# A change to a kernel

A Trainium2 kernel in Tile for eight cores. Each change is traced through the code before it is run; then its result is given, and at the end why.

## The inputs

From the reference program:

~~~python
kernel_name = 'mk_adaln_ffn_d2_seqx_r4_4645cf'
~~~

The reference program's inputs, by name, type and shape, before any split over the cores:

~~~text
x: bfloat16 [16, 256, 256]
cond_1024: bfloat16 [16, 256]
L0_cond_weight_matrix: bfloat16 [512, 256]
L0_cond_W_proj: bfloat16 [256, 256]
L0_cond_b_proj: bfloat16 [256]
L0_ffn_w_gate: bfloat16 [768, 256]
L0_ffn_w_up: bfloat16 [768, 256]
L0_ffn_w_down: bfloat16 [256, 768]
L1_cond_W_z: bfloat16 [256, 256]
L1_cond_U_z: bfloat16 [256, 256]
L1_cond_C_z: bfloat16 [256, 256]
L1_cond_b_z: bfloat16 [256]
L1_cond_W_r: bfloat16 [256, 256]
L1_cond_U_r: bfloat16 [256, 256]
L1_cond_C_r: bfloat16 [256, 256]
L1_cond_b_r: bfloat16 [256]
L1_cond_W: bfloat16 [256, 256]
L1_cond_U: bfloat16 [256, 256]
L1_cond_C: bfloat16 [256, 256]
L1_cond_b: bfloat16 [256]
L1_ffn_gate_w: bfloat16 [256, 8]
L1_ffn_c_fc: bfloat16 [8, 256, 1024]
L1_ffn_fc_bias: bfloat16 [8, 1, 1024]
L1_ffn_c_proj: bfloat16 [8, 1024, 256]
L1_ffn_proj_bias: bfloat16 [8, 1, 256]
~~~

## The kernel

This version passes the check below.

~~~python
import numpy as np
from concourse import mybir, bass_isa
import concourse.bass as bass
from concourse.masks import make_identity, make_upper_triangular
F32 = mybir.dt.float32
BF = mybir.dt.bfloat16
I16 = mybir.dt.int16
U16 = mybir.dt.uint16
U32 = mybir.dt.uint32
I32 = mybir.dt.int32
A = mybir.AluOpType
AF = mybir.ActivationFunctionType
X = mybir.AxisListType.X
ALL = [list(range(8))]
N_SCAN = 6
TOL = 2.0 ** -6
def input_shard_spec():
    ax = ("core_a", "core_b", "hbm")
    return {
        "x": (ax, None, None),
        "cond_1024": (ax, None),
        "L0_ffn_w_gate": (ax, None),
        "L0_ffn_w_up": (ax, None),
        "L0_ffn_w_down": (ax, None),
    }
def kernel(tc, ins, outs):
    nc = tc.nc
    V, S, G, T, SY = nc.vector, nc.scalar, nc.gpsimd, nc.tensor, nc.sync
    out = outs[0]
    def allgather(dst, src):
        with tc.collective(replica_groups=ALL, shared_outs=[dst], sems=1) as cc:
            inc = cc.remote_dma_broadcast_einops(dst, src, remote_sem=cc.sems[0], repeat="R p f -> S p R f")
            cc.wait_inc(cc.sems[0], inc, acquire=[dst])
    with tc.sbuf_pool(name="const", bufs=1) as cp:
        warm = cp.tile([128, 1], F32, name="warm")
        V.memset(warm[:], 0.0)
        S.activation(warm[:], warm[:], AF.Erf)
        xin = cp.tile([128, 4, 256], BF, name="xin")
        SY.dma_start(out=xin[:], in_=ins["x"][:, :, :].rearrange("b (h p) d -> p (b h) d", p=128))
        wproj = cp.tile([128, 2, 256], BF, name="wproj")
        S.dma_start(out=wproj[:], in_=ins["L0_cond_W_proj"][:, :].rearrange("(k p) c -> p k c", p=128))
        cond = cp.tile([2, 256], BF, name="cond")
        SY.dma_start(out=cond[:], in_=ins["cond_1024"][:, :])
        wcond = cp.tile([128, 4, 256], BF, name="wcond")
        S.dma_start(out=wcond[:], in_=ins["L0_cond_weight_matrix"][:, :].rearrange("(k p) c -> p k c", p=128))
        brow = cp.tile([1, 4, 256], BF, name="brow")
        SY.dma_start(out=brow[:, 0, :], in_=ins["L0_cond_b_proj"][:].unsqueeze(0))
        wgu = cp.tile([96, 2, 256], BF, name="wgu")
        SY.dma_start(out=wgu[:, 0, :], in_=ins["L0_ffn_w_gate"][:, :])
        SY.dma_start(out=wgu[:, 1, :], in_=ins["L0_ffn_w_up"][:, :])
        for i, n in enumerate(("L1_cond_b_z", "L1_cond_b_r", "L1_cond_b")):
            SY.dma_start(out=brow[:, 1 + i, :], in_=ins[n][:].unsqueeze(0))
        wdn = cp.tile([96, 256], BF, name="wdn")
        SY.dma_start(out=wdn[:], in_=ins["L0_ffn_w_down"][:, :].rearrange("h (t c) -> (h t) c", t=3))
        cw = cp.tile([128, 3, 2, 256], BF, name="cw")
        xw = cp.tile([128, 3, 2, 256], BF, name="xw")
        uw = cp.tile([128, 3, 2, 256], BF, name="uw")
        for i, s in enumerate(("_z", "_r", "")):
            for t, n in ((cw, "C"), (xw, "W"), (uw, "U")):
                SY.dma_start(out=t[:, i], in_=ins["L1_cond_" + n + s][:, :].rearrange("(k p) c -> p k c", p=128))
        gwb = cp.tile([128, 2, 8], BF, name="gwb")
        SY.dma_start(out=gwb[:], in_=ins["L1_ffn_gate_w"][:, :].rearrange("(k p) c -> p k c", p=128))
        fbrow = cp.tile([64, 128], BF, name="fbrow")
        SY.dma_start(out=fbrow[:], in_=ins["L1_ffn_fc_bias"][:, :, :].rearrange("e o (h p) -> (e o h) p", p=128))
        pbrow = cp.tile([8, 256], BF, name="pbrow")
        SY.dma_start(out=pbrow[:], in_=ins["L1_ffn_proj_bias"][:, :, :].rearrange("e o d -> (e o) d"))
        ltab = nc.inline_tensor(np.tril(np.ones((8, 8), np.float32), -1), name="rank_lt")
        lt = cp.tile([128, 8], F32, name="lt")
        pid = SY.partition_id()
        SY.dma_start(out=lt[:], in_=ltab[bass.ds(pid, 1), :].partition_broadcast(128))
        ident = cp.tile([128, 128], BF, name="ident")
        make_identity(nc, ident[:])
        identf = cp.tile([128, 128], F32, name="identf")
        make_identity(nc, identf[:])
        triu = cp.tile([128, 128], BF, name="triu")
        make_upper_triangular(nc, triu[:], val=1.0, diag=False)
        ones = cp.tile([128, 128], BF, name="ones")
        V.memset(ones[:], 1.0)
        iota8 = cp.tile([128, 8], F32, name="iota8")
        G.iota(iota8[:], [[1, 8]], base=0, channel_multiplier=0, allow_small_or_imprecise_dtypes=True)
        onesf = cp.tile([2, 128], F32, name="onesf")
        V.memset(onesf[:], 1.0)
        def global_max(pp, m, k, nm):
            ev = cp.tile([128, 8, k], F32, name=nm + "_e")
            allgather(ev[:], m)
            lm = cp.tile([128, k], F32, name=nm + "_l")
            V.tensor_reduce(lm[:], ev[:].rearrange("p r f -> p f r"), X, A.max)
            tp = pp.tile([128, 256], F32, name=nm + "_t", tag="gm", bufs=1)
            T.transpose(tp[0:k, 0:128], lm[:], identf[:])
            cm = cp.tile([k, 1], F32, name=nm + "_c")
            V.tensor_reduce(cm[:], tp[0:k, 0:128], X, A.max)
            if k > 1:
                dg = cp.tile([k, k], F32, name=nm + "_d")
                V.tensor_scalar(dg[:], identf[0:k, 0:k], cm[:], None, A.mult)
            else:
                dg = cm
            T.matmul(tp[:, 128 : 128 + k], onesf[0:k, :], dg[:], start=True, stop=True)
            return tp[:, 128 : 128 + k]
        def scales(g, k, nm):
            s = cp.tile([128, k], F32, name=nm + "_s")
            V.tensor_scalar(s[:], g, 1.0 / 32767.0, 1e-12, A.mult, A.max)
            r = cp.tile([128, k], F32, name=nm + "_r")
            V.reciprocal(r[:], s[:])
            return s, r
        def dequant(w, P, nb, nm):
            w3 = w.rearrange("p (n b) -> p n b", b=32)
            am = cp.tile([P, nb], F32, name=nm + "am")
            V.tensor_reduce(am[:], w3, X, A.max, apply_absolute_value=True)
            V.tensor_scalar(am[:], am[:], 1.0 / 7.0, 1e-12, A.mult, A.max)
            rs = cp.tile([P, nb], F32, name=nm + "rs")
            V.reciprocal(rs[:], am[:])
            q = cp.tile([P, nb, 32], F32, name=nm + "q")
            V.tensor_tensor(q[:], w3, rs[:].unsqueeze(2).broadcast_to([P, nb, 32]), A.mult)
            qi = cp.tile([P, nb, 32], I16, name=nm + "qi")
            V.tensor_scalar(qi[:], q[:], 7.0, -8.0, A.min, A.max)
            qb = cp.tile([P, nb, 32], BF, name=nm + "qb")
            V.tensor_tensor(qb[:], qi[:], am[:].unsqueeze(2).broadcast_to([P, nb, 32]), A.mult)
            return qb[:].rearrange("p n b -> p (n b)")
        Ob = cp.tile([128, 6, 512], BF, name="Ob")
        x1T = cp.tile([128, 2, 512], BF, name="x1T")
        with tc.sbuf_pool(name="l0", bufs=1) as lp, tc.psum_pool(name="l0ps", bufs=1) as pp:
            qgu = dequant(wgu[:].rearrange("p a b -> p (a b)"), 96, 16, "gu")
            tps = pp.tile([128, 4, 96], BF, name="tps", tag="tr", bufs=2)
            for j in range(4):
                T.transpose(tps[:, j, :], qgu[:, j * 128 : (j + 1) * 128], ident[0:96, 0:96])
            send1 = lp.tile([128, 384], BF, name="send1")
            V.tensor_copy(send1[:].rearrange("p (i g) -> p g i", g=4), tps[:])
            gath1 = lp.tile([128, 8, 384], BF, name="gath1")
            allgather(gath1[:], send1[:])
            xtp = pp.tile([128, 2, 512], BF, name="xtp", tag="tr", bufs=2)
            for k in range(2):
                for t in range(4):
                    T.transpose(xtp[:, k, t * 128 : (t + 1) * 128], xin[:, t, k * 128 : (k + 1) * 128], ident[:])
            xT = lp.tile([128, 2, 512], BF, name="xT")
            S.activation(xT[:], xtp[:], AF.Copy)
            sm = pp.tile([128, 64], F32, name="sm")
            for k in range(2):
                T.matmul(sm[:, 2 * k : 2 * k + 2], cond[:, k * 128 : (k + 1) * 128], ident[0:2, 0:2], start=True, stop=True)
            for k in range(2):
                T.matmul(sm[:, 8 + k : 9 + k], brow[:, 0, k * 128 : (k + 1) * 128], ident[0:1, 0:1], start=True, stop=True)
            condT = cp.tile([128, 2, 2], BF, name="condT")
            V.tensor_copy(condT[:], sm[:, 0:4].rearrange("p (k b) -> p k b", k=2))
            bias = cp.tile([128, 2, 1], F32, name="bias")
            V.tensor_copy(bias[:], sm[:, 8:10].unsqueeze(2))
            for c in range(2):
                for k in range(2):
                    T.matmul(sm[:, 16 + 2 * c : 18 + 2 * c], wproj[:, k, c * 128 : (c + 1) * 128], condT[:, k, :], start=k == 0, stop=k == 1)
            u0 = cp.tile([128, 2, 2], F32, name="u0")
            V.tensor_tensor(u0[:], sm[:, 16:20].rearrange("p (c b) -> p c b", c=2), bias[:, :, 0:1].broadcast_to([128, 2, 2]), A.add)
            ue = cp.tile([128, 2, 2], F32, name="ue")
            S.activation(ue[:], u0[:], AF.Erf, scale=float(1.0 / np.sqrt(2.0)))
            V.tensor_scalar(ue[:], ue[:], 1.0, 0.5, A.add, A.mult)
            uT = cp.tile([128, 2, 2], BF, name="uT")
            V.tensor_tensor(uT[:], ue[:], u0[:], A.mult)
            for c in range(2):
                for k in range(2):
                    T.matmul(sm[:, 24 + 2 * c : 26 + 2 * c], wcond[:, k, c * 128 : (c + 1) * 128], uT[:, k, :], start=k == 0, stop=k == 1)
            uW = cp.tile([128, 2, 2], F32, name="uW")
            V.tensor_copy(uW[:], sm[:, 24:28].rearrange("p (c b) -> p c b", c=2))
            lg = [pp.tile([128, 512], F32, name="lg%d" % c, tag="gu", bufs=4) for c in range(2)]
            for c in range(2):
                for k in range(2):
                    T.matmul(lg[c][:], wcond[:, 2 + k, c * 128 : (c + 1) * 128], xT[:, k, :], start=k == 0, stop=k == 1)
            lgs = lp.tile([128, 2, 2, 256], F32, name="lgs")
            for c in range(2):
                for b in range(2):
                    S.activation(lgs[:, c, b, :], lg[c][:, b * 256 : (b + 1) * 256], AF.Identity, bias=uW[:, c, b : b + 1])
            lgf = lgs[:].rearrange("p c b t -> p (c b t)")
            mx = cp.tile([128, 1], F32, name="mx")
            V.tensor_reduce(mx[:], lgf, X, A.max, apply_absolute_value=True)
            gx = global_max(pp, mx[:], 1, "gx")
            sx, rx = scales(gx, 1, "sx")
            xi = lp.tile([128, 1024], I16, name="xi")
            V.tensor_scalar(xi[:], lgf, rx[:], None, A.mult)
            xq = lp.tile([128, 2, 512], BF, name="xq")
            V.tensor_scalar(xq[:].rearrange("p a b -> p (a b)"), xi[:], sx[:], None, A.mult)
            condP = cp.tile([128, 2, 34], BF, name="condP")
            G.memset(condP[:], 0.0)
            sel = cp.tile([1, 34], BF, name="sel")
            G.memset(sel[:], 0.0)
            for o in (0, 32):
                G.tensor_copy(condP[:, :, o : o + 2], condT[:])
                G.memset(sel[:, o : o + 2], 1.0)
            vhl = cp.tile([34, 3, 256], BF, name="vhl")
            vhi = cp.tile([34, 3, 256], BF, name="vhi")
            for g in range(3):
                vps = pp.tile([34, 256], F32, name="vps", tag="tr", bufs=2)
                for k in range(2):
                    T.matmul(vps[:], condP[:, k, :], cw[:, g, k, :], start=k == 0, stop=False)
                T.matmul(vps[:], sel[:], brow[:, 1 + g, :], start=False, stop=True)
                V.tensor_copy(vhi[:, g], vps[:])
                V.tensor_copy(vhl[0:32, g], vhi[0:32, g])
                V.tensor_tensor(vhl[32:34, g], vps[32:34, :], vhi[32:34, g], A.subtract)
            bsel = cp.tile([34, 2, 256], BF, name="bsel")
            G.memset(bsel[:], 0.0)
            for o in (0, 32):
                G.tensor_copy(bsel[o : o + 2], ident[o : o + 2, o : o + 2].unsqueeze(2).broadcast_to([2, 2, 256]))
            uwn = cp.tile([128, 2, 2, 256], BF, name="uwn")
            G.tensor_scalar(uwn[:].rearrange("p a b c -> p (a b c)"), uw[:, 1:3].rearrange("p a b c -> p (a b c)"), -1.0, 0.0, A.mult, A.add)
            g1v = gath1[:].rearrange("p r (i g) -> p (r i) g", g=4)
            Gs = lp.tile([128, 6, 512], F32, name="Gs")
            Us = lp.tile([128, 6, 512], F32, name="Us")
            mgu = cp.tile([128, 2, 6], F32, name="mgu")
            for m in range(6):
                for w, dst in ((0, Gs), (1, Us)):
                    ps = pp.tile([128, 512], F32, name="ps_%d" % w, tag="gu", bufs=4)
                    for k in range(2):
                        lhs = g1v[:, m * 128 : (m + 1) * 128, 2 * w + k]
                        T.matmul(ps[:], lhs, xq[:, k, :], start=k == 0, stop=k == 1)
                    S.activation(dst[:, m, :], ps[:], AF.Copy)
                    V.tensor_reduce(mgu[:, w, m : m + 1], dst[:, m, :], X, A.max, apply_absolute_value=True)
            mgu2 = cp.tile([128, 2], F32, name="mgu2")
            V.tensor_reduce(mgu2[:], mgu[:], X, A.max)
            ggu = global_max(pp, mgu2[:], 2, "ggu")
            sgu, rgu = scales(ggu, 2, "sgu")
            qd = dequant(wdn[:], 96, 8, "dn")
            tpd = pp.tile([128, 2, 96], BF, name="tpd", tag="tr", bufs=2)
            for c in range(2):
                T.transpose(tpd[:, c, :], qd[:, c * 128 : (c + 1) * 128], ident[0:96, 0:96])
            send2 = lp.tile([128, 192], BF, name="send2")
            for c in range(2):
                V.tensor_copy(send2[:].rearrange("p (h t c) -> p c h t", t=3, c=2)[:, c], tpd[:, c, :].rearrange("p (h t) -> p h t", t=3))
            gath2 = cp.tile([128, 8, 192], BF, name="gath2")
            allgather(gath2[:], send2[:])
            g2v = gath2[:].rearrange("p r (h m) -> p (r h) m", m=6)
            G16 = lp.tile([128, 6, 512], I16, name="G16")
            U16t = lp.tile([128, 6, 512], I16, name="U16t")
            sig = lp.tile([128, 6, 512], F32, name="sig")
            S16 = lp.tile([128, 6, 512], U16, name="S16")
            P = Gs
            mp = cp.tile([128, 6], F32, name="mp")
            for m in range(6):
                if m == 0:
                    V.tensor_scalar(G16[:, m], Gs[:, m], rgu[:, 0:1], None, A.mult)
                else:
                    G.tensor_scalar(G16[:, m], Gs[:, m], rgu[:, 0:1], 0.0, A.mult, A.add)
                S.activation(sig[:, m], G16[:, m], AF.Sigmoid, scale=sgu[:, 0:1])
                S.activation(S16[:, m], sig[:, m], AF.Copy, scale=65536.0)
                V.tensor_tensor(P[:, m], G16[:, m], S16[:, m], A.mult)
                V.tensor_reduce(mp[:, m : m + 1], P[:, m], X, A.max, apply_absolute_value=True)
            for m in range(6):
                G.tensor_scalar(U16t[:, m], Us[:, m], rgu[:, 1:2], 0.0, A.mult, A.add)
            mp2 = cp.tile([128, 1], F32, name="mp2")
            V.tensor_reduce(mp2[:], mp[:], X, A.max)
            k1 = cp.tile([128, 1], F32, name="k1")
            V.tensor_scalar(k1[:], sgu[:, 0:1], 1.0 / 65536.0, None, A.mult)
            mp3 = cp.tile([128, 1], F32, name="mp3")
            V.tensor_tensor(mp3[:], mp2[:], k1[:], A.mult)
            gp = global_max(pp, mp3[:], 1, "gp")
            sgs, rgs = scales(gp, 1, "sgs")
            k2 = cp.tile([128, 1], F32, name="k2")
            V.tensor_tensor(k2[:], k1[:], rgs[:], A.mult)
            GS16 = lp.tile([128, 6, 512], I16, name="GS16")
            O = sig
            mo = cp.tile([128, 6], F32, name="mo")
            for m in range(6):
                if m == 0:
                    V.tensor_scalar(GS16[:, m], P[:, m], k2[:], None, A.mult)
                else:
                    S.activation(GS16[:, m], P[:, m], AF.Copy, scale=k2[:])
                V.tensor_tensor(O[:, m], GS16[:, m], U16t[:, m], A.mult)
                V.tensor_reduce(mo[:, m : m + 1], O[:, m], X, A.max, apply_absolute_value=True)
            mo2 = cp.tile([128, 1], F32, name="mo2")
            V.tensor_reduce(mo2[:], mo[:], X, A.max)
            k3 = cp.tile([128, 1], F32, name="k3")
            V.tensor_tensor(k3[:], sgs[:], sgu[:, 1:2], A.mult)
            mo3 = cp.tile([128, 1], F32, name="mo3")
            V.tensor_tensor(mo3[:], mo2[:], k3[:], A.mult)
            go = global_max(pp, mo3[:], 1, "go")
            so, ro = scales(go, 1, "so")
            k4 = cp.tile([128, 1], F32, name="k4")
            V.tensor_tensor(k4[:], k3[:], ro[:], A.mult)
            O16 = G16
            for m in range(6):
                late = V.tensor_scalar(O16[:, m], O[:, m], k4[:], None, A.mult)
                if m in (0, 3):
                    S.activation(Ob[:, m], O16[:, m], AF.Copy, scale=so[:])
                elif m in (1, 4):
                    G.tensor_scalar(Ob[:, m], O16[:, m], so[:], 0.0, A.mult, A.add)
                else:
                    V.tensor_scalar(Ob[:, m], O16[:, m], so[:], None, A.mult)
            dps = [pp.tile([128, 512], F32, name="psd%d" % c, tag="gu", bufs=4) for c in range(2)]
            for m in range(6):
                for c in range(2):
                    T.matmul(dps[c][:], g2v[:, c * 128 : (c + 1) * 128, m], Ob[:, m], start=m == 0, stop=m == 5)
            for c in range(2):
                V.tensor_tensor(x1T[:, c, :], dps[c][:], xT[:, c, :], A.add)
        fc = cp.tile([128, 8, 2, 1024], BF, name="fc")
        pj = cp.tile([128, 8, 8, 256], BF, name="pj")
        for e in range(8):
            d1 = SY.dma_start(out=fc[:, e], in_=ins["L1_ffn_c_fc"][e].rearrange("(k p) h -> p k h", p=128))
            d2 = SY.dma_start(out=pj[:, e], in_=ins["L1_ffn_c_proj"][e].rearrange("(k p) d -> p k d", p=128))
            for d in (d1, d2):
                tc.add_manual_dep(d.ins, late.ins.name, mybir.DependencyInfo(mybir.DependencyClass.Sync, mybir.DependencyReason.DATA), reason="keep the DMA engines free for the exchanges")
        hf = [cp.tile([128, 2, 258], F32, name="hf%d" % b) for b in range(2)]
        with tc.sbuf_pool(name="gru", bufs=1) as gp_, tc.psum_pool(name="grups", bufs=1) as pp:
            st = []
            for b in range(2):
                d = {}
                for nm in ("z", "r", "h"):
                    d["p" + nm] = pp.tile([128, 2, 256], F32, name="p%s%d" % (nm, b))
                for sfx, dt in (("b", BF), ("f", F32)):
                    d["Z" + sfx] = gp_.tile([128, 2, 258], dt, name="Z%s%d" % (sfx, b))
                    G.memset(d["Z" + sfx][:], 1.0)
                    d["HH" + sfx] = gp_.tile([128, 2, 258], dt, name="HH%s%d" % (sfx, b))
                    G.memset(d["HH" + sfx][:], 0.0)
                st.append(d)
            dmax = gp_.tile([128, 2], F32, name="dmax")
            def wsl(w, g, k, c):
                return w[:, g, k, c * 128 : (c + 1) * 128]
            def inputs_of(b, g, ps):
                for c in range(2):
                    T.matmul(ps[:, c, :], vhl[:, g, c * 128 : (c + 1) * 128], bsel[:, b, :], start=c == 0, stop=False, skip_group_check=True)
                for k in range(2):
                    for c in range(2):
                        T.matmul(ps[:, c, :], wsl(xw, g, k, c), x1T[:, k, b * 256 : (b + 1) * 256], start=False, stop=False, skip_group_check=True)
            def add(w, g, ps, mv):
                for k in range(2):
                    for c in range(2):
                        T.matmul(ps[:, c, :], wsl(w, g, k, c), mv[:, k, 0:256], start=False, stop=True, skip_group_check=True)
            def flat(t):
                return t[:].rearrange("p c t -> p (c t)")
            def recur(b, Z, HH, dt, hn):
                av = gp_.tile([128, 516], F32, name="av%d" % b, tag="av%d" % b, bufs=2)
                G.tensor_scalar(av[:], flat(Z), -1.0, 1.0, A.mult, A.add)
                S.activation(HH[:, :, 1:257], st[b]["ph"][:], AF.Tanh)
                cv = gp_.tile([128, 516], dt, name="cv%d" % b, tag="cv%d%s" % (b, "f" if dt == F32 else "b"), bufs=2)
                V.tensor_tensor(cv[:], flat(Z), flat(HH), A.mult)
                V.tensor_tensor_scan(flat(hn), av[:], cv[:], 0.0, A.mult, A.add)
            hprev = [None, None]
            delta = [None, None]
            for it in range(N_SCAN):
                last = it == N_SCAN - 1
                sfx, dt = ("f", F32) if last else ("b", BF)
                for b in range(2):
                    d = st[b]
                    hb = hprev[b]
                    Z, HH = d["Z" + sfx], d["HH" + sfx]
                    if it == 0:
                        inputs_of(b, 0, d["pz"])
                        S.activation(Z[:, :, 1:257], d["pz"][:], AF.Sigmoid)
                        inputs_of(b, 2, d["ph"])
                    else:
                        add(uw, 1, d["pr"], hb)
                        r = gp_.tile([128, 2, 256], BF, name="r%d" % b, tag="r%d" % b, bufs=2)
                        S.activation(r[:], d["pr"][:], AF.Sigmoid)
                        rh = gp_.tile([128, 2, 256], BF, name="rh%d" % b, tag="rh%d" % b, bufs=2)
                        V.tensor_tensor(rh[:], r[:], hb[:, :, 0:256], A.mult)
                        add(uw, 0, d["pz"], delta[b])
                        S.activation(Z[:, :, 1:257], d["pz"][:], AF.Sigmoid)
                        add(uw, 2, d["ph"], rh)
                    hn = hf[b] if last else gp_.tile([128, 2, 258], BF, name="hn%d" % b, tag="hn%d" % b, bufs=2)
                    recur(b, Z, HH, dt, hn)
                    if it == 0:
                        inputs_of(b, 1, d["pr"])
                        delta[b] = hn
                    elif not last:
                        add(uwn, 0, d["pr"], hb)
                        add(uwn, 1, d["ph"], rh)
                        dn = gp_.tile([128, 2, 258], BF, name="dn%d" % b, tag="dn%d" % b, bufs=2)
                        V.tensor_tensor(dn[:], hn[:], hb[:], A.subtract)
                        delta[b] = dn
                        if it == N_SCAN - 2:
                            V.tensor_reduce(dmax[:, b : b + 1], flat(dn), X, A.max, apply_absolute_value=True)
                    hprev[b] = hn
            over = gp_.tile([128, 2], BF, name="over")
            V.tensor_scalar(over[:], dmax[:], TOL, None, A.is_gt)
            ops = pp.tile([1, 2], F32, name="ops")
            T.matmul(ops[:], ones[:, 0:1], over[:], start=True, stop=True)
            flag = gp_.tile([1, 1], I32, name="flag")
            V.tensor_reduce(flag[:], ops[:], X, A.max)
            go_on = nc.values_load(flag[0:1, 0:1], min_val=0, max_val=128)
            with tc.If(go_on > 0):
                with tc.For_i(0, 256):
                    for b in range(2):
                        d = st[b]
                        hq = gp_.tile([128, 2, 258], BF, name="hq%d" % b)
                        V.tensor_copy(hq[:], hf[b][:])
                        inputs_of(b, 1, d["pr"])
                        add(uw, 1, d["pr"], hq)
                        r = gp_.tile([128, 2, 256], BF, name="fr%d" % b)
                        S.activation(r[:], d["pr"][:], AF.Sigmoid)
                        rh = gp_.tile([128, 2, 256], BF, name="frh%d" % b)
                        V.tensor_tensor(rh[:], r[:], hq[:, :, 0:256], A.mult)
                        inputs_of(b, 0, d["pz"])
                        add(uw, 0, d["pz"], hq)
                        S.activation(d["Zf"][:, :, 1:257], d["pz"][:], AF.Sigmoid)
                        inputs_of(b, 2, d["ph"])
                        add(uw, 2, d["ph"], rh)
                        recur(b, d["Zf"], d["HHf"], F32, hf[b])
        Hf = hf
        g2v = gath2[:].rearrange("p r (h m) -> p (r h) m", m=6)
        acc = cp.tile([128, 4, 256], F32, name="acc")
        hTb = cp.tile([128, 2, 512], BF, name="hTb")
        for b in range(2):
            V.tensor_copy(hTb[:, :, b * 256 : (b + 1) * 256], Hf[b][:, :, 1:257])
        with tc.sbuf_pool(name="rt", bufs=1) as rp:
            with tc.psum_pool(name="rps", bufs=1) as pp:
                gwf = rp.tile([128, 2, 8], F32, name="gwf")
                V.tensor_copy(gwf[:], gwb[:])
                lps = pp.tile([128, 4, 8], F32, name="lps")
                for t in range(4):
                    for k in range(2):
                        T.matmul(lps[:, t, :], Hf[t // 2][:, k, 1 + (t % 2) * 128 : 129 + (t % 2) * 128], gwf[:, k, :], start=k == 0, stop=k == 1)
                lgt = rp.tile([128, 4, 8], F32, name="lgt")
                V.tensor_copy(lgt[:], lps[:])
                m8 = rp.tile([128, 4, 8], F32, name="m8")
                i8 = rp.tile([128, 4, 8], U32, name="i8")
                for t in range(4):
                    V.max(m8[:, t, :], lgt[:, t, :])
                    V.max_index(i8[:, t, :], m8[:, t, :], lgt[:, t, :])
                i8f = rp.tile([128, 4, 2], F32, name="i8f")
                V.tensor_copy(i8f[:], i8[:, :, 0:2])
                oh = rp.tile([128, 4, 2, 8], BF, name="oh")
                for k in range(2):
                    V.tensor_tensor(oh[:, :, k, :], i8f[:, :, k : k + 1].broadcast_to([128, 4, 8]), iota8[:].unsqueeze(1).broadcast_to([128, 4, 8]), A.is_equal)
                dl = rp.tile([128, 4], F32, name="dl")
                V.tensor_tensor(dl[:], m8[:, :, 0], m8[:, :, 1], A.subtract)
                pr = rp.tile([128, 4, 2], F32, name="pr")
                S.activation(pr[:, :, 0], dl[:], AF.Sigmoid)
                S.activation(pr[:, :, 1], dl[:], AF.Sigmoid, scale=-1.0)
                rank = pp.tile([128, 4, 16], F32, name="rank")
                tot = pp.tile([128, 16], F32, name="tot")
                oh3 = oh[:].rearrange("p t k e -> p t (k e)")
                for t in range(4):
                    T.matmul(tot[:], ones[:], oh3[:, t, :], start=t == 0, stop=t == 3)
                cnt = rp.tile([128, 16], F32, name="cnt")
                V.tensor_copy(cnt[:], tot[:])
                cev = rp.tile([128, 8, 16], F32, name="cev")
                allgather(cev[:], cnt[:])
                for t in range(4):
                    T.matmul(rank[:, t, :], triu[:], oh3[:, t, :], start=True, stop=t == 0)
                    for t2 in range(t):
                        T.matmul(rank[:, t, :], ones[:], oh3[:, t2, :], start=False, stop=t2 == t - 1)
                ranks = rp.tile([128, 4, 16], F32, name="ranks")
                V.tensor_copy(ranks[:], rank[:])
                lo = rp.tile([128, 8, 16], F32, name="lo")
                V.tensor_tensor(lo[:], cev[:], lt[:].unsqueeze(2).broadcast_to([128, 8, 16]), A.mult)
                off = rp.tile([128, 16], F32, name="off")
                V.tensor_reduce(off[:], lo[:].rearrange("p r f -> p f r"), X, A.add)
                t1 = rp.tile([128, 8], F32, name="t1")
                V.tensor_reduce(t1[:], cev[:, :, 0:8].rearrange("p r f -> p f r"), X, A.add)
                V.tensor_tensor(off[:, 8:16], off[:, 8:16], t1[:], A.add)
                V.tensor_tensor(ranks[:], ranks[:], off[:].unsqueeze(1).broadcast_to([128, 4, 16]), A.add)
                keep = rp.tile([128, 4, 16], F32, name="keep")
                V.tensor_scalar(keep[:], ranks[:], 1279.5, None, A.is_lt)
                V.tensor_tensor(keep[:], keep[:], oh3, A.mult)
                keep4 = keep[:].rearrange("p t (k e) -> p t k e", k=2)
                for k in range(2):
                    V.tensor_tensor(keep4[:, :, k, :], keep4[:, :, k, :], pr[:, :, k : k + 1].broadcast_to([128, 4, 8]), A.mult)
                wt = rp.tile([128, 4, 8], F32, name="wt")
                V.tensor_tensor(wt[:], keep4[:, :, 0, :], keep4[:, :, 1, :], A.add)
                wtb = rp.tile([128, 4, 8], BF, name="wtb")
                V.tensor_copy(wtb[:], wt[:])
                wtp = pp.tile([8, 512], BF, name="wtp")
                for t in range(4):
                    T.transpose(wtp[:, t * 128 : (t + 1) * 128], wtb[:, t, :], ident[:])
                wT = rp.tile([8, 512], BF, name="wT")
                V.tensor_copy(wT[:], wtp[:])
                fbp = pp.tile([128, 64], F32, name="fbp")
                T.matmul(fbp[:], fbrow[:], ident[0:64, 0:64], start=True, stop=True)
                fb = rp.tile([128, 64], F32, name="fb")
                V.tensor_copy(fb[:], fbp[:])
            with tc.psum_pool(name="eps", bufs=1) as pp:
                for t in range(4):
                    ps = pp.tile([128, 256], F32, name="po%d" % (t % 4), tag="po", bufs=4)
                    for m in range(6):
                        T.matmul(ps[:], Ob[:, m, t * 128 : (t + 1) * 128], g2v[:, :, m], start=m == 0, stop=False)
                    T.matmul(ps[:], wT[:, t * 128 : (t + 1) * 128], pbrow[:], start=False, stop=True)
                    V.tensor_tensor(acc[:, t, :], ps[:], xin[:, t, :], A.add)
                ob = [rp.tile([128, 256], BF, name="ob%d" % t) for t in range(4)]
                oe = [rp.tile([128, 8, 256], BF, name="oe%d" % t) for t in range(4)]
                ov = out[:, :, :].rearrange("(r b) (h p) d -> p r (b h) d", r=8, p=128)
                def send(ts):
                    with tc.collective(replica_groups=ALL, shared_outs=[oe[t][:] for t in ts], sems=len(ts)) as cc:
                        incs = [cc.remote_dma_broadcast_einops(oe[t][:], ob[t][:], remote_sem=cc.sems[i], repeat="R p f -> S p R f") for i, t in enumerate(ts)]
                        for i, t in enumerate(ts):
                            cc.wait_inc(cc.sems[i], incs[i], acquire=[oe[t][:]])
                    for t in ts:
                        SY.dma_start(out=ov[:, :, t, :], in_=oe[t][:])
                for half in range(2):
                    cols = slice(half * 256, half * 256 + 256)
                    for e in range(8):
                        g = rp.tile([128, 8, 256], BF, name="g", tag="g", bufs=2)
                        for h in range(8):
                            ps = pp.tile([128, 256], F32, name="pf", tag="pf", bufs=4)
                            for k in range(2):
                                T.matmul(ps[:], fc[:, e, k, h * 128 : (h + 1) * 128], hTb[:, k, cols], start=k == 0, stop=k == 1)
                            S.activation(g[:, h, :], ps[:], AF.Gelu, bias=fb[:, e * 8 + h : e * 8 + h + 1])
                        for tt in range(2):
                            t = half * 2 + tt
                            ps = pp.tile([128, 256], F32, name="po", tag="po", bufs=4)
                            for h in range(8):
                                T.matmul(ps[:], g[:, h, tt * 128 : (tt + 1) * 128], pj[:, e, h, :], start=h == 0, stop=h == 7)
                            dst = ob[t][:] if e == 7 else acc[:, t, :]
                            V.scalar_tensor_tensor(dst, ps[:], wt[:, t, e : e + 1], acc[:, t, :], A.mult, A.add)
                    send([half * 2, half * 2 + 1])
~~~

## The check

Each version is built for the chip and then run in the instruction-level simulator with its race detector on. The run must end, and the outputs must be finite and agree with the reference within bounds. A version can fail by a data race, a semaphore race, a deadlock, NaN or inf, wrong values, a read of memory that it has not written, or a refusal by the build. The simulator fills memory that was never written with NaN and refuses most reads of bytes that still belong to an earlier tile. Tile gives a tile its slot at its first write; tiles of one tag take their slots in the order in which the code first writes them, while other ready work may be reordered; a deadlock over slots is found when the kernel is built.

## Change 1, to the kernel above

~~~diff
--- before.py
+++ after.py
@@ -78,8 +78,15 @@
         V.memset(ones[:], 1.0)
         iota8 = cp.tile([128, 8], F32, name="iota8")
         G.iota(iota8[:], [[1, 8]], base=0, channel_multiplier=0, allow_small_or_imprecise_dtypes=True)
-        onesf = cp.tile([2, 128], F32, name="onesf")
-        V.memset(onesf[:], 1.0)
+        st = []
+        for s_ in range(4):
+            d = {}
+            for sfx, dt in (("b", BF), ("f", F32)):
+                d["Z" + sfx] = cp.tile([128, 2, 130], dt, name="Z%s%d" % (sfx, s_))
+                G.memset(d["Z" + sfx][:], 1.0)
+                d["HH" + sfx] = cp.tile([128, 2, 130], dt, name="HH%s%d" % (sfx, s_))
+                G.memset(d["HH" + sfx][:], 0.0)
+            st.append(d)
         def global_max(pp, m, k, nm):
             ev = cp.tile([128, 8, k], F32, name=nm + "_e")
             allgather(ev[:], m)
@@ -89,12 +96,7 @@
             T.transpose(tp[0:k, 0:128], lm[:], identf[:])
             cm = cp.tile([k, 1], F32, name=nm + "_c")
             V.tensor_reduce(cm[:], tp[0:k, 0:128], X, A.max)
-            if k > 1:
-                dg = cp.tile([k, k], F32, name=nm + "_d")
-                V.tensor_scalar(dg[:], identf[0:k, 0:k], cm[:], None, A.mult)
-            else:
-                dg = cm
-            T.matmul(tp[:, 128 : 128 + k], onesf[0:k, :], dg[:], start=True, stop=True)
+            T.transpose(tp[:, 128 : 128 + k], cm[:].broadcast_to([k, 128]), identf[0:k, 0:k])
             return tp[:, 128 : 128 + k]
         def scales(g, k, nm):
             s = cp.tile([128, k], F32, name=nm + "_s")
@@ -119,6 +121,17 @@
         Ob = cp.tile([128, 6, 512], BF, name="Ob")
         x1T = cp.tile([128, 2, 512], BF, name="x1T")
         with tc.sbuf_pool(name="l0", bufs=1) as lp, tc.psum_pool(name="l0ps", bufs=1) as pp:
+            xtp = pp.tile([128, 2, 512], BF, name="xtp", tag="tr", bufs=2)
+            for k in range(2):
+                for t in range(4):
+                    T.transpose(xtp[:, k, t * 128 : (t + 1) * 128], xin[:, t, k * 128 : (k + 1) * 128], ident[:])
+            xT = lp.tile([128, 2, 512], BF, name="xT")
+            S.activation(xT[:], xtp[:], AF.Copy)
+            sm = pp.tile([128, 64], F32, name="sm")
+            for k in range(2):
+                T.matmul(sm[:, 2 * k : 2 * k + 2], cond[:, k * 128 : (k + 1) * 128], ident[0:2, 0:2], start=True, stop=True)
+            for k in range(2):
+                T.matmul(sm[:, 8 + k : 9 + k], brow[:, 0, k * 128 : (k + 1) * 128], ident[0:1, 0:1], start=True, stop=True)
             qgu = dequant(wgu[:].rearrange("p a b -> p (a b)"), 96, 16, "gu")
             tps = pp.tile([128, 4, 96], BF, name="tps", tag="tr", bufs=2)
             for j in range(4):
@@ -127,17 +140,6 @@
             V.tensor_copy(send1[:].rearrange("p (i g) -> p g i", g=4), tps[:])
             gath1 = lp.tile([128, 8, 384], BF, name="gath1")
             allgather(gath1[:], send1[:])
-            xtp = pp.tile([128, 2, 512], BF, name="xtp", tag="tr", bufs=2)
-            for k in range(2):
-                for t in range(4):
-                    T.transpose(xtp[:, k, t * 128 : (t + 1) * 128], xin[:, t, k * 128 : (k + 1) * 128], ident[:])
-            xT = lp.tile([128, 2, 512], BF, name="xT")
-            S.activation(xT[:], xtp[:], AF.Copy)
-            sm = pp.tile([128, 64], F32, name="sm")
-            for k in range(2):
-                T.matmul(sm[:, 2 * k : 2 * k + 2], cond[:, k * 128 : (k + 1) * 128], ident[0:2, 0:2], start=True, stop=True)
-            for k in range(2):
-                T.matmul(sm[:, 8 + k : 9 + k], brow[:, 0, k * 128 : (k + 1) * 128], ident[0:1, 0:1], start=True, stop=True)
             condT = cp.tile([128, 2, 2], BF, name="condT")
             V.tensor_copy(condT[:], sm[:, 0:4].rearrange("p (k b) -> p k b", k=2))
             bias = cp.tile([128, 2, 1], F32, name="bias")
@@ -166,37 +168,17 @@
                 for b in range(2):
                     S.activation(lgs[:, c, b, :], lg[c][:, b * 256 : (b + 1) * 256], AF.Identity, bias=uW[:, c, b : b + 1])
             lgf = lgs[:].rearrange("p c b t -> p (c b t)")
+            mx2 = cp.tile([128, 2], F32, name="mx2")
+            for c in range(2):
+                V.tensor_reduce(mx2[:, c : c + 1], lgs[:, c].rearrange("p b t -> p (b t)"), X, A.max, apply_absolute_value=True)
             mx = cp.tile([128, 1], F32, name="mx")
-            V.tensor_reduce(mx[:], lgf, X, A.max, apply_absolute_value=True)
+            V.tensor_reduce(mx[:], mx2[:], X, A.max)
             gx = global_max(pp, mx[:], 1, "gx")
             sx, rx = scales(gx, 1, "sx")
             xi = lp.tile([128, 1024], I16, name="xi")
             V.tensor_scalar(xi[:], lgf, rx[:], None, A.mult)
             xq = lp.tile([128, 2, 512], BF, name="xq")
             V.tensor_scalar(xq[:].rearrange("p a b -> p (a b)"), xi[:], sx[:], None, A.mult)
-            condP = cp.tile([128, 2, 34], BF, name="condP")
-            G.memset(condP[:], 0.0)
-            sel = cp.tile([1, 34], BF, name="sel")
-            G.memset(sel[:], 0.0)
-            for o in (0, 32):
-                G.tensor_copy(condP[:, :, o : o + 2], condT[:])
-                G.memset(sel[:, o : o + 2], 1.0)
-            vhl = cp.tile([34, 3, 256], BF, name="vhl")
-            vhi = cp.tile([34, 3, 256], BF, name="vhi")
-            for g in range(3):
-                vps = pp.tile([34, 256], F32, name="vps", tag="tr", bufs=2)
-                for k in range(2):
-                    T.matmul(vps[:], condP[:, k, :], cw[:, g, k, :], start=k == 0, stop=False)
-                T.matmul(vps[:], sel[:], brow[:, 1 + g, :], start=False, stop=True)
-                V.tensor_copy(vhi[:, g], vps[:])
-                V.tensor_copy(vhl[0:32, g], vhi[0:32, g])
-                V.tensor_tensor(vhl[32:34, g], vps[32:34, :], vhi[32:34, g], A.subtract)
-            bsel = cp.tile([34, 2, 256], BF, name="bsel")
-            G.memset(bsel[:], 0.0)
-            for o in (0, 32):
-                G.tensor_copy(bsel[o : o + 2], ident[o : o + 2, o : o + 2].unsqueeze(2).broadcast_to([2, 2, 256]))
-            uwn = cp.tile([128, 2, 2, 256], BF, name="uwn")
-            G.tensor_scalar(uwn[:].rearrange("p a b c -> p (a b c)"), uw[:, 1:3].rearrange("p a b c -> p (a b c)"), -1.0, 0.0, A.mult, A.add)
             g1v = gath1[:].rearrange("p r (i g) -> p (r i) g", g=4)
             Gs = lp.tile([128, 6, 512], F32, name="Gs")
             Us = lp.tile([128, 6, 512], F32, name="Us")
@@ -213,6 +195,29 @@
             V.tensor_reduce(mgu2[:], mgu[:], X, A.max)
             ggu = global_max(pp, mgu2[:], 2, "ggu")
             sgu, rgu = scales(ggu, 2, "sgu")
+            condP = cp.tile([128, 2, 34], BF, name="condP")
+            G.memset(condP[:], 0.0)
+            sel = cp.tile([1, 34], BF, name="sel")
+            G.memset(sel[:], 0.0)
+            for o in (0, 32):
+                G.tensor_copy(condP[:, :, o : o + 2], condT[:])
+                G.memset(sel[:, o : o + 2], 1.0)
+            vhl = cp.tile([34, 3, 256], BF, name="vhl")
+            vhi = cp.tile([34, 3, 256], BF, name="vhi")
+            for g in range(3):
+                vps = pp.tile([34, 256], F32, name="vps", tag="tr", bufs=2)
+                for k in range(2):
+                    T.matmul(vps[:], condP[:, k, :], cw[:, g, k, :], start=k == 0, stop=False)
+                T.matmul(vps[:], sel[:], brow[:, 1 + g, :], start=False, stop=True)
+                V.tensor_copy(vhi[:, g], vps[:])
+                V.tensor_copy(vhl[0:32, g], vhi[0:32, g])
+                V.tensor_tensor(vhl[32:34, g], vps[32:34, :], vhi[32:34, g], A.subtract)
+            bsel = cp.tile([34, 2, 256], BF, name="bsel")
+            G.memset(bsel[:], 0.0)
+            for o in (0, 32):
+                G.tensor_copy(bsel[o : o + 2], ident[o : o + 2, o : o + 2].unsqueeze(2).broadcast_to([2, 2, 256]))
+            uwn = cp.tile([128, 2, 2, 256], BF, name="uwn")
+            G.tensor_scalar(uwn[:].rearrange("p a b c -> p (a b c)"), uw[:, 1:3].rearrange("p a b c -> p (a b c)"), -1.0, 0.0, A.mult, A.add)
             qd = dequant(wdn[:], 96, 8, "dn")
             tpd = pp.tile([128, 2, 96], BF, name="tpd", tag="tr", bufs=2)
             for c in range(2):
@@ -235,7 +240,10 @@
                 else:
                     G.tensor_scalar(G16[:, m], Gs[:, m], rgu[:, 0:1], 0.0, A.mult, A.add)
                 S.activation(sig[:, m], G16[:, m], AF.Sigmoid, scale=sgu[:, 0:1])
-                S.activation(S16[:, m], sig[:, m], AF.Copy, scale=65536.0)
+                if m in (2, 5):
+                    V.tensor_scalar(S16[:, m], sig[:, m], 65536.0, None, A.mult)
+                else:
+                    S.activation(S16[:, m], sig[:, m], AF.Copy, scale=65536.0)
                 V.tensor_tensor(P[:, m], G16[:, m], S16[:, m], A.mult)
                 V.tensor_reduce(mp[:, m : m + 1], P[:, m], X, A.max, apply_absolute_value=True)
             for m in range(6):
@@ -292,108 +300,109 @@
             d2 = SY.dma_start(out=pj[:, e], in_=ins["L1_ffn_c_proj"][e].rearrange("(k p) d -> p k d", p=128))
             for d in (d1, d2):
                 tc.add_manual_dep(d.ins, late.ins.name, mybir.DependencyInfo(mybir.DependencyClass.Sync, mybir.DependencyReason.DATA), reason="keep the DMA engines free for the exchanges")
-        hf = [cp.tile([128, 2, 258], F32, name="hf%d" % b) for b in range(2)]
+        hf = [cp.tile([128, 2, 130], F32, name="hf%d" % s_) for s_ in range(4)]
         with tc.sbuf_pool(name="gru", bufs=1) as gp_, tc.psum_pool(name="grups", bufs=1) as pp:
-            st = []
             for b in range(2):
-                d = {}
-                for nm in ("z", "r", "h"):
-                    d["p" + nm] = pp.tile([128, 2, 256], F32, name="p%s%d" % (nm, b))
-                for sfx, dt in (("b", BF), ("f", F32)):
-                    d["Z" + sfx] = gp_.tile([128, 2, 258], dt, name="Z%s%d" % (sfx, b))
-                    G.memset(d["Z" + sfx][:], 1.0)
-                    d["HH" + sfx] = gp_.tile([128, 2, 258], dt, name="HH%s%d" % (sfx, b))
-                    G.memset(d["HH" + sfx][:], 0.0)
-                st.append(d)
-            dmax = gp_.tile([128, 2], F32, name="dmax")
+                pz = pp.tile([128, 2, 256], F32, name="pz%d" % b)
+                for h in range(2):
+                    d = st[2 * b + h]
+                    prh = pp.tile([128, 2, 2, 128], F32, name="prh%d%d" % (b, h))
+                    d["pz"], d["pr"], d["ph"] = pz[:, :, h * 128 : (h + 1) * 128], prh[:, 0], prh[:, 1]
+                    d["xh"] = gp_.tile([128, 2, 128], F32, name="xh%d%d" % (b, h))
+            dmax = gp_.tile([128, 4], F32, name="dmax")
             def wsl(w, g, k, c):
                 return w[:, g, k, c * 128 : (c + 1) * 128]
-            def inputs_of(b, g, ps):
+            def inputs_of(s_, g, ps, first):
+                tok = slice(s_ * 128, s_ * 128 + 128)
                 for c in range(2):
-                    T.matmul(ps[:, c, :], vhl[:, g, c * 128 : (c + 1) * 128], bsel[:, b, :], start=c == 0, stop=False, skip_group_check=True)
+                    T.matmul(ps[:, c, :], vhl[:, g, c * 128 : (c + 1) * 128], bsel[:, s_ // 2, 0:128], start=first and c == 0, stop=False, skip_group_check=True)
                 for k in range(2):
                     for c in range(2):
-                        T.matmul(ps[:, c, :], wsl(xw, g, k, c), x1T[:, k, b * 256 : (b + 1) * 256], start=False, stop=False, skip_group_check=True)
+                        T.matmul(ps[:, c, :], wsl(xw, g, k, c), x1T[:, k, tok], start=False, stop=False, skip_group_check=True)
             def add(w, g, ps, mv):
                 for k in range(2):
                     for c in range(2):
-                        T.matmul(ps[:, c, :], wsl(w, g, k, c), mv[:, k, 0:256], start=False, stop=True, skip_group_check=True)
+                        T.matmul(ps[:, c, :], wsl(w, g, k, c), mv[:, k, 0:128], start=False, stop=True, skip_group_check=True)
             def flat(t):
                 return t[:].rearrange("p c t -> p (c t)")
-            def recur(b, Z, HH, dt, hn):
-                av = gp_.tile([128, 516], F32, name="av%d" % b, tag="av%d" % b, bufs=2)
+            def recur(s_, Z, HH, dt, hn, before):
+                av = gp_.tile([128, 260], F32, name="av%d" % s_, tag="av%d" % s_, bufs=2)
                 G.tensor_scalar(av[:], flat(Z), -1.0, 1.0, A.mult, A.add)
-                S.activation(HH[:, :, 1:257], st[b]["ph"][:], AF.Tanh)
-                cv = gp_.tile([128, 516], dt, name="cv%d" % b, tag="cv%d%s" % (b, "f" if dt == F32 else "b"), bufs=2)
+                S.activation(HH[:, :, 1:129], st[s_]["ph"], AF.Tanh)
+                if s_ % 2:
+                    G.tensor_copy(HH[:, :, 0:1], before[:, :, 128:129])
+                cv = gp_.tile([128, 260], dt, name="cv%d" % s_, tag="cv%d%s" % (s_, "f" if dt == F32 else "b"), bufs=2)
                 V.tensor_tensor(cv[:], flat(Z), flat(HH), A.mult)
                 V.tensor_tensor_scan(flat(hn), av[:], cv[:], 0.0, A.mult, A.add)
-            hprev = [None, None]
-            delta = [None, None]
+            hprev = [None] * 4
+            delta = [None] * 4
             for it in range(N_SCAN):
                 last = it == N_SCAN - 1
                 sfx, dt = ("f", F32) if last else ("b", BF)
-                for b in range(2):
-                    d = st[b]
-                    hb = hprev[b]
+                for s_ in (0, 2, 1, 3):
+                    d = st[s_]
+                    hb = hprev[s_]
                     Z, HH = d["Z" + sfx], d["HH" + sfx]
                     if it == 0:
-                        inputs_of(b, 0, d["pz"])
-                        S.activation(Z[:, :, 1:257], d["pz"][:], AF.Sigmoid)
-                        inputs_of(b, 2, d["ph"])
+                        inputs_of(s_, 0, d["pz"], s_ % 2 == 0)
+                        S.activation(Z[:, :, 1:129], d["pz"], AF.Sigmoid)
+                        inputs_of(s_, 2, d["ph"], True)
                     else:
                         add(uw, 1, d["pr"], hb)
-                        r = gp_.tile([128, 2, 256], BF, name="r%d" % b, tag="r%d" % b, bufs=2)
-                        S.activation(r[:], d["pr"][:], AF.Sigmoid)
-                        rh = gp_.tile([128, 2, 256], BF, name="rh%d" % b, tag="rh%d" % b, bufs=2)
-                        V.tensor_tensor(rh[:], r[:], hb[:, :, 0:256], A.mult)
-                        add(uw, 0, d["pz"], delta[b])
-                        S.activation(Z[:, :, 1:257], d["pz"][:], AF.Sigmoid)
+                        r = gp_.tile([128, 2, 128], BF, name="r%d" % s_, tag="r%d" % s_, bufs=2)
+                        S.activation(r[:], d["pr"], AF.Sigmoid)
+                        rh = gp_.tile([128, 2, 128], BF, name="rh%d" % s_, tag="rh%d" % s_, bufs=2)
+                        V.tensor_tensor(rh[:], r[:], hb[:, :, 0:128], A.mult)
+                        add(uw, 0, d["pz"], delta[s_])
+                        S.activation(Z[:, :, 1:129], d["pz"], AF.Sigmoid)
                         add(uw, 2, d["ph"], rh)
-                    hn = hf[b] if last else gp_.tile([128, 2, 258], BF, name="hn%d" % b, tag="hn%d" % b, bufs=2)
-                    recur(b, Z, HH, dt, hn)
+                    hn = hf[s_] if last else gp_.tile([128, 2, 130], BF, name="hn%d" % s_, tag="hn%d" % s_, bufs=2)
+                    recur(s_, Z, HH, dt, hn, hprev[s_ - 1])
                     if it == 0:
-                        inputs_of(b, 1, d["pr"])
-                        delta[b] = hn
+                        S.activation(d["xh"][:], d["ph"], AF.Copy)
+                        inputs_of(s_, 1, d["pr"], False)
+                        delta[s_] = hn
                     elif not last:
                         add(uwn, 0, d["pr"], hb)
-                        add(uwn, 1, d["ph"], rh)
-                        dn = gp_.tile([128, 2, 258], BF, name="dn%d" % b, tag="dn%d" % b, bufs=2)
-                        V.tensor_tensor(dn[:], hn[:], hb[:], A.subtract)
-                        delta[b] = dn
+                        S.activation(d["ph"], d["xh"][:], AF.Copy)
+                        dn = gp_.tile([128, 2, 130], BF, name="dn%d" % s_, tag="dn%d" % s_, bufs=2)
+                        G.tensor_tensor(flat(dn), flat(hn), flat(hb), A.subtract)
+                        delta[s_] = dn
                         if it == N_SCAN - 2:
-                            V.tensor_reduce(dmax[:, b : b + 1], flat(dn), X, A.max, apply_absolute_value=True)
-                    hprev[b] = hn
-            over = gp_.tile([128, 2], BF, name="over")
+                            V.tensor_reduce(dmax[:, s_ : s_ + 1], flat(dn), X, A.max, apply_absolute_value=True)
+                    hprev[s_] = hn
+            over = gp_.tile([128, 4], BF, name="over")
             V.tensor_scalar(over[:], dmax[:], TOL, None, A.is_gt)
-            ops = pp.tile([1, 2], F32, name="ops")
+            ops = pp.tile([1, 4], F32, name="ops")
             T.matmul(ops[:], ones[:, 0:1], over[:], start=True, stop=True)
             flag = gp_.tile([1, 1], I32, name="flag")
             V.tensor_reduce(flag[:], ops[:], X, A.max)
             go_on = nc.values_load(flag[0:1, 0:1], min_val=0, max_val=128)
             with tc.If(go_on > 0):
                 with tc.For_i(0, 256):
-                    for b in range(2):
-                        d = st[b]
-                        hq = gp_.tile([128, 2, 258], BF, name="hq%d" % b)
-                        V.tensor_copy(hq[:], hf[b][:])
-                        inputs_of(b, 1, d["pr"])
-                        add(uw, 1, d["pr"], hq)
-                        r = gp_.tile([128, 2, 256], BF, name="fr%d" % b)
-                        S.activation(r[:], d["pr"][:], AF.Sigmoid)
-                        rh = gp_.tile([128, 2, 256], BF, name="frh%d" % b)
-                        V.tensor_tensor(rh[:], r[:], hq[:, :, 0:256], A.mult)
-                        inputs_of(b, 0, d["pz"])
-                        add(uw, 0, d["pz"], hq)
-                        S.activation(d["Zf"][:, :, 1:257], d["pz"][:], AF.Sigmoid)
-                        inputs_of(b, 2, d["ph"])
+                    for s_ in (0, 2, 1, 3):
+                        d = st[s_]
+                        hq = gp_.tile([128, 2, 130], BF, name="hq%d" % s_)
+                        V.tensor_copy(hq[:], hf[s_][:])
+                        ps = pp.tile([128, 2, 2, 128], F32, name="fps", tag="fps", bufs=1)
+                        inputs_of(s_, 1, ps[:, 0], True)
+                        add(uw, 1, ps[:, 0], hq)
+                        r = gp_.tile([128, 2, 128], BF, name="fr%d" % s_)
+                        S.activation(r[:], ps[:, 0], AF.Sigmoid)
+                        rh = gp_.tile([128, 2, 128], BF, name="frh%d" % s_)
+                        V.tensor_tensor(rh[:], r[:], hq[:, :, 0:128], A.mult)
+                        inputs_of(s_, 0, ps[:, 1], False)
+                        add(uw, 0, ps[:, 1], hq)
+                        S.activation(d["Zf"][:, :, 1:129], ps[:, 1], AF.Sigmoid)
+                        inputs_of(s_, 2, d["ph"], True)
                         add(uw, 2, d["ph"], rh)
-                        recur(b, d["Zf"], d["HHf"], F32, hf[b])
+                        recur(s_, d["Zf"], d["HHf"], F32, hf[s_], hf[s_ - 1])
         Hf = hf
         g2v = gath2[:].rearrange("p r (h m) -> p (r h) m", m=6)
         acc = cp.tile([128, 4, 256], F32, name="acc")
         hTb = cp.tile([128, 2, 512], BF, name="hTb")
-        for b in range(2):
-            V.tensor_copy(hTb[:, :, b * 256 : (b + 1) * 256], Hf[b][:, :, 1:257])
+        for t in range(4):
+            S.activation(hTb[:, :, t * 128 : (t + 1) * 128], Hf[t][:, :, 1:129], AF.Copy)
         with tc.sbuf_pool(name="rt", bufs=1) as rp:
             with tc.psum_pool(name="rps", bufs=1) as pp:
                 gwf = rp.tile([128, 2, 8], F32, name="gwf")
@@ -401,7 +410,7 @@
                 lps = pp.tile([128, 4, 8], F32, name="lps")
                 for t in range(4):
                     for k in range(2):
-                        T.matmul(lps[:, t, :], Hf[t // 2][:, k, 1 + (t % 2) * 128 : 129 + (t % 2) * 128], gwf[:, k, :], start=k == 0, stop=k == 1)
+                        T.matmul(lps[:, t, :], Hf[t][:, k, 1:129], gwf[:, k, :], start=k == 0, stop=k == 1)
                 lgt = rp.tile([128, 4, 8], F32, name="lgt")
                 V.tensor_copy(lgt[:], lps[:])
                 m8 = rp.tile([128, 4, 8], F32, name="m8")
~~~

### Trace

1. Hunks, in order.
 - `onesf` goes. Four `Z`/`HH` sets of 130 columns in bf16 and fp32 are now made in `cp`.
 - `global_max`: the ones matmul becomes a transpose of a broadcast `cm`.
 - `xtp`, `xT` and the first `sm` matmuls move before `dequant` of `wgu` (tags `tr`, `sm`).
 - `mx` is reduced in two parts through `mx2`.
 - The `condP`..`uwn` block moves after `scales(ggu...)` (tag `tr`).
 - `S16` for m = 2 and 5 moves to VectorE.
 - The GRU works on four 128-token segments with new PSUM tiles `prh` and `fps`, SBUF tile `xh`, and a carry into `HH[:, :, 0:1]`.
 - `hf`, `hTb` and `lps` are indexed by segment.

2. `T.transpose(tp[:, 128 : 128 + k], cm[:].broadcast_to([k, 128]), identf[0:k, 0:k])`. Input is [k, 128] fp32 and output [128, k] fp32 in PSUM. The Trainium skill gives a transpose as `in.T @ identity`, written in the input dtype, so out[p, j] = cm[j]. For k = 2, each partition receives both maxima; for k = 1, the single one. The broadcast is along the free dimension and dim 0 keeps its k partitions. The transpose clears bits in the `tp` bank, but nothing accumulates there and `cm` has already been read out. No user of `onesf` or `dg` remains. Closed.

3. Does the reordering under tag `tr` block? First writes are now `xtp`, `tps`, `vps` three times, `tpd`, over two slots. `xtp` is freed by `S.activation(xT[:], xtp[:], AF.Copy)` and `tps` by the copy to `send1`. `vps` g=0 takes the first, g=1 the second, g=2 waits for g=0's subtract, and `tpd` follows g=1. No holder waits on a later tile. PSUM in this pool is `tr` 2, `sm` 1, `gu` 4, `gm` 1, which makes 8 banks. `condT` is written before the moved block, and `vhl`, `bsel`, `uwn` are first read in the GRU. Closed by code order.

4. `mx2` has both columns written before `V.tensor_reduce(mx[:], mx2[:]...)`, and the max of the two halves is the old max. `S16` on VectorE is SBUF to SBUF, fp32 to uint16, with the same factor 65536. Does rounding or saturation differ between engines? The Trainium skill does not say. The passing code splits `GS16` between VectorE (m = 0) and ScalarE with int16 outputs, but that does not prove the case of 65536. One quantisation step in S16 is 1/65536 and harmless; a sigmoid that rounds to 65536 needs an argument near 12, which the printed lines do not establish. Left as a small risk.

5. PSUM in the GRU. `pz%d` is 2*256*4 = 2048 bytes, two banks. `prh` is 2*2*128*4 = 2048 bytes, four banks. `ops` takes one and `fps` one. Total 8, exactly the limit.

6. Written-bits of `pz`. The trip order is 0, 2, 1, 3. Segment 0 has `start=first and c == 0`, which clears the whole bank; its c=1 matmul finds clear bits and overwrites. Segment 1 has `first` False and different columns (128..255 of each c), so its bits are still clear and it overwrites. Could segment 1's matmul go ahead of segment 0's start? Both write the same bank of one tile, where Tile gives two TensorE instructions queue order; segment 0 is earlier in code, and matmuls issue and complete in program order. Segment 1 also comes after segment 0's whole chain in the trip. Later trips only add: `add(uw, 0, d["pz"], delta[s_])`.

7. Written-bits of `prh`. At it=0, `inputs_of(s_, 2, d["ph"], True)` clears the bank and sets bits on `ph`. Then Tanh reads it, `xh` copies it, and `inputs_of(s_, 1, d["pr"], False)` finds the `pr` bits clear and overwrites. At it=1, `add(uw, 2, d["ph"], rh)` adds, Tanh reads, and `S.activation(d["ph"], d["xh"][:], AF.Copy)` restores the inputs. The Trainium skill says ScalarE writes neither set nor clear bits, and nothing starts a group in that bank since it=0. At it=2 the bits are therefore set and the matmul adds to the restored value. The write is fp32, legal for PSUM. `pr` is corrected by `uwn` index 0, which is -`uw[:, 1]`, the r matrix. `pr` and `ph` share a bank between ScalarE and TensorE; Tile serializes same-bank pairs of different engines within one tensor. Closed.

8. The scan. Flat length is 2*130 = 260. Column 0 has Z=1, so av=0 and the state becomes HH[0]. For segments 0 and 2 that is 0 from the memset. For 1 and 3, `G.tensor_copy(HH[:, :, 0:1], before[:, :, 128:129])` gives the state after the segment's token 127. Column 129 has Z=1 and HH=0. Is `before` ready? At it=0, s_=1 takes `hprev[0]`, set earlier in that trip; s_=3 takes `hprev[2]`. For s_=0, `hprev[-1]` is None but `if s_ % 2` keeps it from being read. In the last trip `before` is `hf[0]`, fp32, already scanned. `hb[:, :, 0:128]` holds the previous state of each token, column 0 being the carry. Tanh writes only 1:129, so the carry survives. The change is bf16 rounding of the carry in early trips only.

9. Slots: `hn` it=2 reuses it=0's slot. Its readers at it=1 (`rh`, the three `add`s on `hb` and `delta`, `dn`), and segment 1's carry copy at it=0, all stand before that write. `dn` of it=4 serves it=5. `dmax` gets all four columns at it=4. `G.tensor_tensor(flat(dn)...)` has SBUF operands only. No cycle.

10. Fallback loop: `fps` starts with `ps[:, 0]` True, then `ps[:, 1]` with False on clear bits; `ph` restarts with True. `hf[s_ - 1]` for odd s_ was updated in the same trip. `xh` is no longer needed there. Legal.

11. Space. `cp` rounded to 32 bytes per tile: inputs and constants 20608, `st` 4*(544+544+1056+1056) = 12800, maxima and scales 672, `dequant` 4224+2112, `Ob`+`x1T` 8192, small tiles through `mx` 256, `condP`..`uwn` 6400, `mgu`s 96, `gath2` 3072, statistics 320, `fc`+`pj` 65536, `hf` 4224, `acc`+`hTb` 6144. Sum 134656. `l0` sums to 78976. If every tile of both pools were held at once, that is 213632, against about 208 KiB: about 640 over.

12. Must they coexist? A tile gets its slot at first write. `acc` and `hTb` (6144) are first written after `l0` has ended. `hf` is first written in the last GRU trip. Without those 10368 bytes the peak during `l0`, with `fc` and `pj` resident, is 203264, which fits. Only an allocator reserving a whole pool ahead would refuse, and that is not shown.

13. Later pools: the GRU adds about 48 KB to `cp` and `rt` about 30 KB, both well inside. `Hf[t][:, k, 1:129]` and `hTb[:, :, t*128...]` match batch t//2, half t%2.

14. Weighing. The riskiest access is the ScalarE restore of `ph` followed by accumulation; it closes because the it=0 matmul set the bits and no later start hits that bank before the fallback loop. No failure certain on every schedule was found. What remains is the tight space (build refusal), then the uint16 conversion. The forecast is a pass, with refusal for space as the main doubt.

Verdict before the run: it passes the check (chance of passing: 66 in 100).

### Result

The version was refused by the build.

~~~text
ValueError: Not enough space for pool "l0" with 77.125 kb per partition, max_allocated=0 in MemoryType.SB. There was 76.34375 kb per partition left
Pool allocated at kernel.py:142
~~~

## Trying a fix

Step 11 found the excess; step 12 wrongly waived it. The message's `l0` needs 77.125 kb with 76.34375 left: 800 bytes short (step 11 said 640), since `cp` is reserved whole. Moving the fp32 `Z`/`HH` sets, idle during `l0`, into `gru` frees 8448.

~~~diff
--- before.py
+++ after.py
@@ -82,9 +82,8 @@
         for s_ in range(4):
             d = {}
-            for sfx, dt in (("b", BF), ("f", F32)):
-                d["Z" + sfx] = cp.tile([128, 2, 130], dt, name="Z%s%d" % (sfx, s_))
-                G.memset(d["Z" + sfx][:], 1.0)
-                d["HH" + sfx] = cp.tile([128, 2, 130], dt, name="HH%s%d" % (sfx, s_))
-                G.memset(d["HH" + sfx][:], 0.0)
+            d["Zb"] = cp.tile([128, 2, 130], BF, name="Zb%d" % s_)
+            G.memset(d["Zb"][:], 1.0)
+            d["HHb"] = cp.tile([128, 2, 130], BF, name="HHb%d" % s_)
+            G.memset(d["HHb"][:], 0.0)
             st.append(d)
         def global_max(pp, m, k, nm):
@@ -310,4 +309,8 @@
                     d["pz"], d["pr"], d["ph"] = pz[:, :, h * 128 : (h + 1) * 128], prh[:, 0], prh[:, 1]
                     d["xh"] = gp_.tile([128, 2, 128], F32, name="xh%d%d" % (b, h))
+                    d["Zf"] = gp_.tile([128, 2, 130], F32, name="Zf%d" % (2 * b + h))
+                    G.memset(d["Zf"][:], 1.0)
+                    d["HHf"] = gp_.tile([128, 2, 130], F32, name="HHf%d" % (2 * b + h))
+                    G.memset(d["HHf"][:], 0.0)
             dmax = gp_.tile([128, 4], F32, name="dmax")
             def wsl(w, g, k, c):
~~~

The room beside `cp` rises by 8.25 kb to about 84.6 kb, above the 77.125 kb of `l0`. The `gru` pool grows to about 56 kb, which fits after `l0` ends. All fp32 sets are still filled before the last trip and the fallback loop. The refusal hid every later check, so the broadcast transpose, the `ph` restore and the uint16 conversion remain untested; a pass is the likelier result. Chance of passing: 79 in 100.

The patched version passed the check.

The run confirms that the space now suffices and that no second fault shows in this check; the patched version was not run on a chip. The patch cures the fault for the check. It gives up the early fill of the fp32 sets, which now wait for `gru` to have room; the bf16 sets keep theirs. The `Z` half alone, 4224 bytes, would also cover the shortage; no run tested either half alone.

## Why change 1 failed

A pool takes the sum over its tags of its slots, whole, beside every open pool. The rule comes from the message together with the tag rule: the request is the sum of all fourteen `l0` tiles. Before the change about 11552 bytes were spare, which protected the same lines. The four sets, less `onesf` and `dg`, plus `mx2` and the larger `hf`, added 12352.

On a chip. The build refuses this version, so no program exists and nothing reaches a chip.

The trace in hindsight. Step 11 had the right sum for `l0`, and its total was already over the limit. Step 12 discarded it, asking "Must they coexist?" and subtracting 10368 bytes of `hf`, `acc` and `hTb` because "A tile gets its slot at first write".

That rule times the use of a slot inside its pool. It was taken, unchecked, to shrink the pool. `cp` stays open over the whole kernel with `bufs=1`, and each of those names is its own tag, so its bytes are part of `const` while `l0` is open. The step even named the whole-pool reading and set it aside.

The gap between the step's shortage and the true one is 160 bytes, which are not visible in the printed tiles.

Step 4 left the uint16 conversion of `S16` open. The patched version keeps those lines and passed, so it was not a fault in the check. Step 14 ranked refusal as the main doubt but still forecast a pass.

To carry over. When a change adds tiles to a pool, or moves them into one that stays open, add up every pool that is open at the same time and compare the sum with the limit. Count each pool whole: every padded tag, late ones included, times its `bufs`. The moment of a tile's first write does not reduce what its pool reserves.
